# Parameter vectors loaded as rows and transposed on TensorE, with the next image's first two input transposes moved later

A Trainium2 kernel in raw Bass, reviewed for correctness before it was run.

## The reference

~~~python
import numpy as np
import jax
import jax.numpy as jnp
def _softmax(x, axis=-1):
    return jax.nn.softmax(x, axis=axis)
def _gelu(x):
    return jax.nn.gelu(x, approximate=True)
def _silu(x):
    return jax.nn.silu(x)
def _sigmoid(x):
    return jax.nn.sigmoid(x)
def _layernorm(x, axis=-1, eps=1e-5):
    m = jnp.mean(x, axis=axis, keepdims=True)
    v = jnp.var(x, axis=axis, keepdims=True)
    return (x - m) / jnp.sqrt(v + eps)
def _scatter_add(tgt, idx, src, axis=0):
    return tgt.at[idx].add(src)
def _segment_sum(src, seg, n):
    return jax.ops.segment_sum(src, seg, n)
kernel_name = 'mk_conv_seq_d1_conv_nhwc512_e2e14b'
def setup_inputs(seed: int = 0):
    np.random.seed(seed)
    _w = jnp.asarray
    def _rec_inputs():
        import jax
        import jax.numpy as jnp
        _gk = jax.random.key(seed)
        x = 7.22e-05 + 1 * jax.random.normal(jax.random.fold_in(_gk, 1), (16, 32, 32, 512), jnp.float32)
        return x
    x = _rec_inputs()
    def _L0_conv_setup():
        import jax, jax.numpy as jnp
        import numpy as np
        GROUPS = 32
        EPS = 0.001
        def group_norm(x, gamma, beta):
            B, H, W, C = x.shape
            g = GROUPS
            xg = x.reshape(B, H, W, g, C // g)
            mean = jnp.mean(xg, axis=(1, 2, 4), keepdims=True)
            var = jnp.var(xg, axis=(1, 2, 4), keepdims=True)
            xn = (xg - mean) * jax.lax.rsqrt(var + EPS)
            xn = xn.reshape(B, H, W, C)
            return xn * gamma + beta
        key = jax.random.key(seed)
        ks = jax.random.split(key, 8)
        B, H, W, C = (16, 32, 32, 512)
        s = C ** (-0.5)
        return {'x': jax.random.normal(ks[0], (B, H, W, C), jnp.float32), 'gamma': jnp.ones((C,), jnp.float32), 'beta': jnp.zeros((C,), jnp.float32), 'wq': jax.random.normal(ks[1], (C, C), jnp.float32) * s, 'bq': jnp.zeros((C,), jnp.float32), 'wk': jax.random.normal(ks[2], (C, C), jnp.float32) * s, 'bk': jnp.zeros((C,), jnp.float32), 'wv': jax.random.normal(ks[3], (C, C), jnp.float32) * s, 'bv': jnp.zeros((C,), jnp.float32), 'wp': jax.random.normal(ks[4], (C, C), jnp.float32) * s, 'bp': jnp.zeros((C,), jnp.float32), 'index': 0}
    _L0_conv_all = _L0_conv_setup()
    _L0_conv_in = {k: v for k, v in _L0_conv_all.items() if k in ('gamma', 'beta', 'wq', 'bq', 'wk', 'bk', 'wv', 'bv', 'wp', 'bp', )}
    del _L0_conv_all
    return {
        "x": x,
        "L0_conv_gamma": _L0_conv_in["gamma"],
        "L0_conv_beta": _L0_conv_in["beta"],
        "L0_conv_wq": _L0_conv_in["wq"],
        "L0_conv_bq": _L0_conv_in["bq"],
        "L0_conv_wk": _L0_conv_in["wk"],
        "L0_conv_bk": _L0_conv_in["bk"],
        "L0_conv_wv": _L0_conv_in["wv"],
        "L0_conv_bv": _L0_conv_in["bv"],
        "L0_conv_wp": _L0_conv_in["wp"],
        "L0_conv_bp": _L0_conv_in["bp"],
    }
def reference(x, L0_conv_gamma, L0_conv_beta, L0_conv_wq, L0_conv_bq, L0_conv_wk, L0_conv_bk, L0_conv_wv, L0_conv_bv, L0_conv_wp, L0_conv_bp):
    import jax
    import jax.numpy as jnp
    def _L0_conv_ref(x, gamma, beta, wq, bq, wk, bk, wv, bv, wp, bp, index):
        import jax, jax.numpy as jnp
        import numpy as np
        GROUPS = 32
        EPS = 0.001
        def group_norm(x, gamma, beta):
            B, H, W, C = x.shape
            g = GROUPS
            xg = x.reshape(B, H, W, g, C // g)
            mean = jnp.mean(xg, axis=(1, 2, 4), keepdims=True)
            var = jnp.var(xg, axis=(1, 2, 4), keepdims=True)
            xn = (xg - mean) * jax.lax.rsqrt(var + EPS)
            xn = xn.reshape(B, H, W, C)
            return xn * gamma + beta
        B, H, W, C = x.shape
        N = H * W
        residual = x
        xn = group_norm(x, gamma, beta)
        xf = xn.reshape(B, N, C)
        q = xf @ wq + bq
        k = xf @ wk + bk
        v = xf @ wv + bv
        scores = jnp.einsum('bnc,bmc->bnm', q, k) * C ** (-0.5)
        attn = jax.nn.softmax(scores, axis=-1)
        out = jnp.einsum('bnm,bmc->bnc', attn, v)
        out = out @ wp + bp
        return out.reshape(B, H, W, C) + residual
    def _gn(v, G=32, eps=1e-5):
        B_, H_, W_, C_ = v.shape
        g = v.reshape(B_, H_, W_, G, C_ // G)
        m = jnp.mean(g, axis=(1, 2, 4), keepdims=True)
        s = jnp.var(g, axis=(1, 2, 4), keepdims=True)
        return ((g - m) / jnp.sqrt(s + eps)).reshape(v.shape)
    def _ln_c(v, eps=1e-6):
        m = jnp.mean(v, axis=-1, keepdims=True)
        s = jnp.var(v, axis=-1, keepdims=True)
        return (v - m) / jnp.sqrt(s + eps)
    def _ln_t(v, eps=1e-5):
        m = jnp.mean(v, axis=-1, keepdims=True)
        s = jnp.var(v, axis=-1, keepdims=True)
        return (v - m) / jnp.sqrt(s + eps)
    def _to_tokens(v):
        B_, H_, W_, C_ = v.shape
        return v.reshape(B_, H_ * W_, C_)
    def _from_tokens(t, like):
        return t.reshape(like.shape)
    x = _L0_conv_ref(x, L0_conv_gamma, L0_conv_beta, L0_conv_wq, L0_conv_bq, L0_conv_wk, L0_conv_bk, L0_conv_wv, L0_conv_bv, L0_conv_wp, L0_conv_bp, 0)
    return x
_drawn_inputs = setup_inputs
def setup_inputs(seed=0):
    import zlib
    import numpy as np
    out = dict(_drawn_inputs(seed))
    spreads = {'L0_conv_gamma': (1.0, 0.2),
     'L0_conv_beta': (0.0, 0.1),
     'L0_conv_bq': (0.0, 0.8),
     'L0_conv_bk': (0.0, 0.8),
     'L0_conv_bv': (0.0, 0.1),
     'L0_conv_bp': (0.0, 0.1)}
    factors = {}
    for name, (base, spread) in spreads.items():
        noise = np.random.default_rng([zlib.crc32(name.encode()), seed]).standard_normal(out[name].shape)
        drawn = base * np.exp(spread * noise) if base else spread * noise
        out[name] = jnp.asarray(drawn.astype(out[name].dtype))
    for name, factor in factors.items():
        out[name] = (out[name] * factor).astype(out[name].dtype)
    return out
~~~

## The kernel before

This version passed the check below.

~~~python
import concourse.bass as bass
from concourse import mybir
from contextlib import ExitStack
FP32 = mybir.dt.float32
F32R = mybir.dt.float32r
ALU = mybir.AluOpType
ACT = mybir.ActivationFunctionType
AX = mybir.AxisListType
P = 128
BANK = 512
GROUPS = 32
EPS = 0.001
def group_norm_attention(nc, x, gamma, beta, wq, bq, wk, bk, wv, bv, wp, bp, out):
    B, H, W, C = x.shape
    N = H * W
    KC = C // P
    NT = N // P
    NH = N // BANK
    TH = NT // NH
    PG = P // (C // GROUPS)
    CG = C // GROUPS
    SCALE = float(C) ** -0.5
    assert C == BANK and N == 2 * BANK and NT % 2 == 0
    x_rows = x.rearrange("b h w c -> b (h w) c").rearrange("b (t p) c -> b p t c", p=P)
    out_rows = out.rearrange("b h w c -> b (h w) c").rearrange("b (t p) c -> b p t c", p=P)
    ctx = ExitStack()
    with ctx:
        def sb(name, shape, dt=FP32, where=ctx):
            return where.enter_context(nc.sbuf_tensor(name, shape, dt))
        def sem(name):
            return ctx.enter_context(nc.semaphore(name))
        ident = sb("ident", [P, P])
        ones = sb("ones", [P, P])
        group_avg = sb("group_avg", [P, P])
        gamma_c = sb("gamma_c", [P, KC])
        beta_c = sb("beta_c", [P, KC])
        bq_c = sb("bq_c", [P, KC])
        bk_c = sb("bk_c", [P, KC])
        bv_c = sb("bv_c", [P, KC])
        bv_wide = sb("bv_wide", [P, KC, P])
        bp_row = sb("bp_row", [1, C])
        minus_half = sb("minus_half", [P, KC])
        wk_bq = sb("wk_bq", [P, KC])
        wq_bk = sb("wq_bk", [P, KC])
        bqbk_part = sb("bqbk_part", [P, 1])
        bqbk = sb("bqbk", [P, 1])
        out_bias = sb("out_bias", [P, C])
        x_in = sb("x_in", [P, NT, C])
        x_res = sb("x_res", [P, NT, C])
        x_t = sb("x_t", [P, KC, N])
        xn_hi = sb("xn_hi", [P, KC, N], F32R)
        xn_lo = sb("xn_lo", [P, KC, N], F32R)
        a_hi = sb("a_hi", [P, KC, C], F32R)
        a_lo = sb("a_lo", [P, KC, C], F32R)
        m_hi = sb("m_hi", [P, KC, C], F32R)
        m_lo = sb("m_lo", [P, KC, C], F32R)
        prob = sb("prob", [P, N])
        pt_hi = sb("pt_hi", [P, NT, P], F32R)
        pt_lo = sb("pt_lo", [P, NT, P], F32R)
        bn = sb("bn", [P, KC, NH, 6])
        mv = sb("mv", [P, KC, 2])
        g_mean = sb("g_mean", [P, KC])
        dev = sb("dev", [P, KC])
        g_var = sb("g_var", [P, KC])
        rstd = sb("rstd", [P, KC])
        scale_c = sb("scale_c", [P, KC])
        shift_c = sb("shift_c", [P, KC])
        row_w = sb("row_w", [P, KC])
        row_p = sb("row_p", [P, KC])
        row_s = sb("row_s", [P, 1])
        row_0 = sb("row_0", [P, 1])
        row_junk = sb("row_junk", [P, C])
        row_x = sb("row_x", [P, NT])
        row = sb("row", [P, NT])
        row_scaled = sb("row_scaled", [P, NT])
        top = sb("top", [P, NT])
        top_neg = sb("top_neg", [P, NT])
        exp_bias = sb("exp_bias", [P, NT])
        total = sb("total", [P, NT])
        total_inv = sb("total_inv", [P, NT])
        with ExitStack() as setup:
            w_q, w_k, w_v, w_p = (sb(n, [P, KC, C], where=setup) for n in ("w_q", "w_k", "w_v", "w_p"))
            wq_t, wk_t, wv_t = (sb(n, [P, KC, C], where=setup) for n in ("wq_t", "wk_t", "wv_t"))
        t_hi = sb("t_hi", [P, KC, N], F32R)
        t_lo = sb("t_lo", [P, KC, N], F32R)
        v_hi = sb("v_hi", [P, NT, C], F32R)
        v_lo = sb("v_lo", [P, NT, C], F32R)
        psum = ctx.enter_context(nc.psum_tensor("psum", [P, 8, BANK], FP32))
        scores = psum[:, 0:2, :].rearrange("p b n -> p (b n)")
        pt_ps = psum[:, 2:4, :]
        o_ps = psum[:, 4, :]
        work = [psum[:, 5, :], psum[:, 6, :]]
        stat = psum[:, 7, :]
        s_wload = [sem(f"w_loaded{i}") for i in range(4)]
        s_small = sem("small_loaded")
        s_const = sem("constants_made")
        s_set = sem("setup_product_done")
        s_wt = sem("setup_weight_read")
        s_seth = sem("setup_hi_ready")
        s_setr = sem("setup_bank_read")
        s_setv = sem("setup_vector_step")
        s_x = [sem(f"x_half{h}_loaded") for h in range(NH)]
        s_res = sem("residual_ready")
        s_row = sem("row_terms_ready")
        s_work = sem("work_bank_full")
        s_free = sem("work_bank_read")
        s_hi = sem("hi_part_ready")
        s_stin = sem("stat_input_ready")
        s_stat = sem("stat_bank_full")
        s_sv = sem("stat_step")
        s_rv = sem("row_step")
        s_rp = sem("row_product_done")
        s_pw_in = sem("variance_ready")
        s_pw = sem("rstd_ready")
        s_norm = sem("chunk_normed")
        s_xh = sem("xn_hi_ready")
        s_xl = sem("xn_lo_ready")
        s_s = sem("scores_done")
        s_top = sem("top_ready")
        s_topn = sem("top_neg_ready")
        s_eb = sem("exp_bias_ready")
        s_p = sem("prob_ready")
        s_pt = sem("pt_bank_full")
        s_pth = sem("pt_hi_ready")
        s_ptl = sem("pt_lo_ready")
        s_o = sem("o_done")
        s_ti = sem("total_inv_ready")
        s_y = sem("out_tile_ready")
        s_st = [sem(f"out_tile{i}_stored") for i in range(NT)]
        block = ctx.enter_context(nc.Block())
        def use_x(n, i):
            return n * 3 * NT + i
        def use_t(n, c):
            return n * 3 * NT + NT + c
        def use_v(n, m):
            return n * 3 * NT + 2 * NT + m
        SET_WQ, SET_WK, SET_A, SET_WV, SET_M, SET_VEC, SET_BIAS = (0, KC, 2 * KC, 3 * KC, 4 * KC, 5 * KC, 5 * KC + 1)
        def weight_use(u):
            return u < SET_A or SET_WV <= u < SET_M
        def reads(u):
            return sum(weight_use(v) == weight_use(u) for v in range(u + 1))
        STAT_STEPS = 7
        @block.sync
        def _(sp):
            for h in range(NH):
                sp.dma_start(x_in[:, h * TH:(h + 1) * TH, :],
                             x_rows[0, :, h * TH:(h + 1) * TH, :]).then_inc(s_x[h], 16)
            for w, dst, s in ((wq, w_q, 0), (wk, w_k, 1), (wv, w_v, 2), (wp, w_p, 3)):
                sp.dma_start(dst[:], w.rearrange("(k p) n -> p k n", p=P)).then_inc(s_wload[s], 16)
            def image(b, more):
                if more:
                    sp.wait_ge(s_row, b + 1)
                    sp.wait_ge(s_res, b * NT + NT)
                    for h in range(NH):
                        sp.dma_start(x_in[:, h * TH:(h + 1) * TH, :],
                                     x_rows[b + 1, :, h * TH:(h + 1) * TH, :]).then_inc(s_x[h], 16)
                for i in range(NT):
                    sp.wait_ge(s_y, b * NT + i + 1)
                    sp.dma_start(out_rows[b, :, i, :], x_res[:, i, :]).then_inc(s_st[i], 16)
            if B > 1:
                with sp.Fori(0, B - 1) as b:
                    image(b, True)
            image(B - 1, False)
            for i in range(NT):
                sp.wait_ge(s_st[i], 16 * B)
        @block.gpsimd
        def _(pool):
            nc.gpsimd.memset(ones[:], 1.0).then_inc(s_const, 1)
            nc.gpsimd.memset(group_avg[:], 1.0 / CG).then_inc(s_const, 1)
            nc.gpsimd.memset(minus_half[:], -0.5).then_inc(s_const, 1)
            pool.wait_ge(s_const, 3)
            nc.gpsimd.affine_select(out=ident[:], in_=ones[:], compare_op=ALU.is_equal, fill=0.0, base=0,
                                    pattern=[[-1, P]], channel_multiplier=1).then_inc(s_const, 1)
            g = group_avg[:].rearrange("p (g c) -> p g c", c=CG)
            nc.gpsimd.affine_select(out=g, in_=g, compare_op=ALU.is_ge, fill=0.0, base=0,
                                    pattern=[[-CG, PG], [0, CG]], channel_multiplier=1).then_inc(s_const, 1)
            pool.wait_ge(s_const, 5)
            nc.gpsimd.affine_select(out=g, in_=g, compare_op=ALU.is_ge, fill=0.0, base=CG - 1,
                                    pattern=[[CG, PG], [0, CG]], channel_multiplier=-1).then_inc(s_const, 1)
            def root(n):
                pool.wait_ge(s_pw_in, n + 1)
                nc.gpsimd.tensor_tensor(rstd[:], g_var[:], minus_half[:], ALU.pow).then_inc(s_pw, 1)
            root(0)
            pool.wait_ge(s_setr, reads(SET_BIAS))
            def image(b, more):
                for i in range(NT):
                    pool.wait_ge(s_x[i // TH], b * 16 + 16)
                    pool.wait_ge(s_st[i], b * 16)
                    nc.gpsimd.tensor_tensor(x_res[:, i, :], x_in[:, i, :], out_bias[:],
                                            ALU.add).then_inc(s_res, 1)
                if more:
                    root(b + 1)
            if B > 1:
                with pool.Fori(0, B - 1) as b:
                    image(b, True)
            image(B - 1, False)
        @block.scalar
        def _(act):
            for src, dst in ((gamma, gamma_c), (beta, beta_c), (bq, bq_c), (bk, bk_c), (bv, bv_c)):
                act.dma_start(dst[:], src.rearrange("(k p) -> p k", p=P),
                              allow_slow_non_contiguous=True).then_inc(s_small, 16)
            act.dma_start(bp_row[:], bp.rearrange("(o c) -> o c", o=1)).then_inc(s_small, 16)
            def tile_exp(b, i):
                act.wait_ge(s_eb, b * NT + i + 1)
                nc.scalar.activation(prob[:], scores, ACT.Exp, bias=exp_bias[:, i:i + 1], scale=SCALE,
                                     accum_out=total[:, i:i + 1]).then_inc(s_p, 1)
            def xn_split(n, first=0, end=KC):
                for k in range(first, end):
                    act.wait_ge(s_norm, n * KC + k + 1)
                    nc.scalar.activation(xn_hi[:, k, :], x_t[:, k, :], ACT.Copy).then_inc(s_xh, 1)
            def t_hi_part(n, c):
                h, j = c // KC, c % KC
                act.wait_ge(s_work, use_t(n, c) + 1)
                nc.scalar.activation(t_hi[:, j, h * BANK:(h + 1) * BANK], work[use_t(0, c) % 2], ACT.Identity,
                                     bias=wk_bq[:, j:j + 1]).then_inc(s_hi, 1)
            def pt_hi_part(b, i):
                for g in range(2):
                    act.wait_ge(s_pt, b * 2 * NT + 2 * i + g + 1)
                    nc.scalar.activation(pt_hi[:, g * KC:(g + 1) * KC, :].rearrange("p m n -> p (m n)"),
                                         pt_ps[:, g, :], ACT.Copy).then_inc(s_pth, 1)
            def weight_copies(u0, dst):
                for j in range(KC):
                    act.wait_ge(s_set, u0 + j + 1)
                    nc.scalar.activation(dst[:, j, :], psum[:, (u0 + j) % 4, :], ACT.Copy).then_inc(s_wt, 1)
            def setup_hi_parts(u0, dst):
                for k in range(KC):
                    act.wait_ge(s_set, u0 + k + 1)
                    nc.scalar.activation(dst[:, k, :], psum[:, (u0 + k) % 4, :], ACT.Copy).then_inc(s_seth, 1)
            weight_copies(SET_WQ, wq_t)
            weight_copies(SET_WK, wk_t)
            setup_hi_parts(SET_A, a_hi)
            weight_copies(SET_WV, wv_t)
            xn_split(0)
            setup_hi_parts(SET_M, m_hi)
            act.wait_ge(s_setr, reads(SET_VEC))
            t_hi_part(0, 0)
            def image(b, more):
                for c in range(1, NT):
                    t_hi_part(b, c)
                for m in range(NT):
                    if m == NT - 1:
                        tile_exp(b, 0)
                    act.wait_ge(s_work, use_v(b, m) + 1)
                    nc.scalar.activation(v_hi[:, m, :], work[use_v(0, m) % 2], ACT.Copy).then_inc(s_hi, 1)
                for i in range(1, NT):
                    pt_hi_part(b, i - 1)
                    if i == NT - 1 and more:
                        act.wait_ge(s_s, b * NT + NT)
                        xn_split(b + 1, 0, 2)
                    tile_exp(b, i)
                if more:
                    xn_split(b + 1, 2, KC)
                pt_hi_part(b, NT - 1)
                if more:
                    t_hi_part(b + 1, 0)
            if B > 1:
                with act.Fori(0, B - 1) as b:
                    image(b, True)
            image(B - 1, False)
        @block.vector
        def _(dve):
            def lo_part(dst, src, hi, signal):
                nc.vector.tensor_tensor(dst, src, hi.bitcast(FP32), ALU.subtract).then_inc(signal, 1)
            def x_evict(n, i):
                dve.wait_ge(s_work, use_x(n, i) + 1)
                nc.vector.tensor_copy(x_t[:, :, i * P:(i + 1) * P],
                                      work[use_x(0, i) % 2].rearrange("p (k n) -> p k n", k=KC)).then_inc(s_free, 1)
            def half_stats(n, h):
                dve.wait_ge(s_free, use_x(n, (h + 1) * TH - 1) + 1)
                for k in range(KC):
                    last = nc.vector.bn_stats(bn[:, k, h, :], x_t[:, k, h * BANK:(h + 1) * BANK])
                last.then_inc(s_sv, 1)
            def channel_stats(n):
                for k in range(KC):
                    last = nc.vector.bn_aggr(mv[:, k, :], bn[:, k, :, :].rearrange("p h s -> p (h s)"))
                last.then_inc(s_stin, 1)
            def group_variance(n):
                dve.wait_ge(s_stin, n * 4 + 1)
                dve.wait_ge(s_stat, n * 4 + 1)
                nc.vector.tensor_copy(g_mean[:], stat[:, 0:KC])
                nc.vector.tensor_tensor(dev[:], mv[:, :, 0], stat[:, 0:KC], ALU.subtract).then_inc(s_sv, 1)
                dve.wait_ge(s_sv, n * STAT_STEPS + 3)
                nc.vector.tensor_tensor(dev[:], dev[:], dev[:], ALU.mult).then_inc(s_sv, 1)
                dve.wait_ge(s_sv, n * STAT_STEPS + 4)
                nc.vector.tensor_tensor(dev[:], dev[:], mv[:, :, 1], ALU.add).then_inc(s_stin, 1)
            def norm(n):
                dve.wait_ge(s_stat, n * 4 + 2)
                nc.vector.tensor_scalar(g_var[:], stat[:, 0:KC], EPS, None, ALU.add).then_inc(s_pw_in, 1)
                dve.wait_ge(s_pw, n + 1)
                nc.vector.tensor_tensor(scale_c[:], rstd[:], gamma_c[:], ALU.mult).then_inc(s_sv, 1)
                dve.wait_ge(s_sv, n * STAT_STEPS + 5)
                nc.vector.tensor_tensor(dev[:], g_mean[:], scale_c[:], ALU.mult).then_inc(s_sv, 1)
                dve.wait_ge(s_sv, n * STAT_STEPS + 6)
                nc.vector.tensor_tensor(shift_c[:], beta_c[:], dev[:], ALU.subtract).then_inc(s_sv, 1)
                dve.wait_ge(s_sv, n * STAT_STEPS + 7)
                for k in range(KC):
                    nc.vector.tensor_scalar(x_t[:, k, :], x_t[:, k, :], scale_c[:, k:k + 1], shift_c[:, k:k + 1],
                                            ALU.mult, ALU.add).then_inc(s_norm, 1)
            def xn_lo_parts(n):
                for k in range(KC):
                    dve.wait_ge(s_xh, n * KC + k + 1)
                    lo_part(xn_lo[:, k, :], x_t[:, k, :], xn_hi[:, k, :], s_xl)
            def t_lo_part(n, c):
                h, j = c // KC, c % KC
                dve.wait_ge(s_hi, n * 2 * NT + c + 1)
                at = (slice(None), j, slice(h * BANK, (h + 1) * BANK))
                nc.vector.scalar_tensor_tensor(out=t_lo[at], in0=work[use_t(0, c) % 2], scalar=wk_bq[:, j:j + 1],
                                               in1=t_hi[at].bitcast(FP32), op0=ALU.add,
                                               op1=ALU.subtract).then_inc(s_free, 1)
            ROW_STEPS = 3
            def row_sums(n):
                nc.vector.tensor_tensor(row_w[:], scale_c[:], wq_bk[:], ALU.mult).then_inc(s_rv, 1)
                nc.vector.tensor_tensor(row_p[:], shift_c[:], wq_bk[:], ALU.mult).then_inc(s_rv, 1)
                dve.wait_ge(s_rv, n * ROW_STEPS + 2)
                nc.vector.reduce_sum(row_s[:], row_p[:], AX.X).then_inc(s_stin, 1)
            def row_spread(n):
                dve.wait_ge(s_stat, n * 4 + 3)
                nc.vector.tensor_tensor(row_0[:], bqbk[:], stat[:, 0:1], ALU.add)
                for k in range(KC):
                    last = nc.vector.tensor_scalar(row_junk[:, k * P:(k + 1) * P], ident[:], row_w[:, k:k + 1],
                                                   None, ALU.mult)
                last.then_inc(s_stin, 1)
            def row_term(n, i):
                if i == 0:
                    dve.wait_ge(s_stat, n * 4 + 4)
                dve.wait_ge(s_rp, n * NT + i)
                nc.vector.tensor_tensor_reduce(out=row_junk[:], in0=x_in[:, i, :], in1=stat, scale=1.0,
                                               scalar=0.0, op0=ALU.mult, op1=ALU.add,
                                               accum_out=row_x[:, i:i + 1]).then_inc(s_rp, 1)
            def row_finish(n):
                dve.wait_ge(s_rp, n * NT + NT)
                nc.vector.tensor_scalar(row[:], row_x[:], row_0[:], None, ALU.add).then_inc(s_rv, 1)
                dve.wait_ge(s_rv, n * ROW_STEPS + 3)
                nc.vector.tensor_scalar(row_scaled[:], row[:], SCALE, None, ALU.mult).then_inc(s_row, 1)
            def pt_lo_part(b, i):
                for g in range(2):
                    dve.wait_ge(s_pth, b * 2 * NT + 2 * i + g + 1)
                    part = slice(g * KC, (g + 1) * KC)
                    lo_part(pt_lo[:, part, :].rearrange("p m n -> p (m n)"), pt_ps[:, g, :],
                            pt_hi[:, part, :].rearrange("p m n -> p (m n)"), s_ptl)
            def tile_top(b, i):
                dve.wait_ge(s_s, b * NT + i + 1)
                nc.vector.reduce_max(top[:, i:i + 1], scores, AX.X).then_inc(s_top, 1)
                dve.wait_ge(s_top, b * NT + i + 1)
                nc.vector.tensor_scalar(top_neg[:, i:i + 1], top[:, i:i + 1], row[:, i:i + 1], -SCALE,
                                        ALU.add, ALU.mult).then_inc(s_topn, 1)
                dve.wait_ge(s_topn, b * NT + i + 1)
                nc.vector.tensor_scalar(exp_bias[:, i:i + 1], top_neg[:, i:i + 1], row_scaled[:, i:i + 1], None,
                                        ALU.add).then_inc(s_eb, 1)
            def tile_out(b, i):
                dve.wait_ge(s_p, b * NT + i + 1)
                nc.vector.reciprocal(total_inv[:, i:i + 1], total[:, i:i + 1]).then_inc(s_ti, 1)
                dve.wait_ge(s_o, b * NT + i + 1)
                dve.wait_ge(s_res, b * NT + i + 1)
                dve.wait_ge(s_ti, b * NT + i + 1)
                nc.vector.scalar_tensor_tensor(out=x_res[:, i, :], in0=o_ps, scalar=total_inv[:, i:i + 1],
                                               in1=x_res[:, i, :], op0=ALU.mult, op1=ALU.add).then_inc(s_y, 1)
            def setup_lo_parts(u0, hi, lo):
                for k in range(KC):
                    dve.wait_ge(s_seth, reads(u0 + k))
                    lo_part(lo[:, k, :], psum[:, (u0 + k) % 4, :], hi[:, k, :], s_setr)
            dve.wait_ge(s_small, 16 * 6)
            dve.wait_ge(s_const, 6)
            for k in range(KC):
                nc.vector.tensor_scalar(bv_wide[:, k, :], ones[:], bv_c[:, k:k + 1], None, ALU.mult).then_inc(s_setv, 1)
            nc.vector.tensor_tensor(dev[:], bq_c[:], bk_c[:], ALU.mult).then_inc(s_setv, 1)
            dve.wait_ge(s_setv, KC + 1)
            nc.vector.reduce_sum(bqbk_part[:], dev[:], AX.X).then_inc(s_setv, 1)
            for i in range(NT):
                x_evict(0, i)
                if i % TH == TH - 1:
                    half_stats(0, i // TH)
            dve.wait_ge(s_sv, NH)
            channel_stats(0)
            group_variance(0)
            norm(0)
            setup_lo_parts(SET_A, a_hi, a_lo)
            xn_lo_parts(0)
            setup_lo_parts(SET_M, m_hi, m_lo)
            dve.wait_ge(s_set, SET_VEC + 1)
            vec = psum[:, SET_VEC % 4, :]
            nc.vector.tensor_copy(wk_bq[:], vec[:, 0:KC]).then_inc(s_setv, 1)
            nc.vector.tensor_copy(wq_bk[:], vec[:, KC:2 * KC]).then_inc(s_setv, 1)
            nc.vector.tensor_copy(bqbk[:], vec[:, 2 * KC:2 * KC + 1]).then_inc(s_setr, 1)
            dve.wait_ge(s_set, SET_BIAS + 1)
            nc.vector.tensor_copy(out_bias[:], psum[:, SET_BIAS % 4, :]).then_inc(s_setr, 1)
            t_lo_part(0, 0)
            def image(b, more):
                row_sums(b)
                for c in range(1, NT):
                    t_lo_part(b, c)
                    if c == 1:
                        row_spread(b)
                    if c >= 4:
                        row_term(b, c - 4)
                for m in range(NT):
                    if m == NT - 2:
                        row_finish(b)
                        tile_top(b, 0)
                    dve.wait_ge(s_hi, b * 2 * NT + NT + m + 1)
                    lo_part(v_lo[:, m, :], work[use_v(0, m) % 2], v_hi[:, m, :], s_free)
                    if m < NT // 2:
                        row_term(b, NT // 2 + m)
                for i in range(NT):
                    if more and i == 5:
                        dve.wait_ge(s_sv, (b + 1) * STAT_STEPS + NH)
                    if i >= 2:
                        tile_out(b, i - 2)
                    if more and i == 5:
                        channel_stats(b + 1)
                    if i >= 1:
                        pt_lo_part(b, i - 1)
                    if i >= 1:
                        tile_top(b, i)
                    if more:
                        if i < NT // 2:
                            x_evict(b + 1, 2 * i)
                            x_evict(b + 1, 2 * i + 1)
                        if i == 1:
                            half_stats(b + 1, 0)
                        if i == 4:
                            half_stats(b + 1, 1)
                        if i == 5:
                            group_variance(b + 1)
                        if i == 6:
                            norm(b + 1)
                if more:
                    xn_lo_parts(b + 1)
                tile_out(b, NT - 2)
                pt_lo_part(b, NT - 1)
                if more:
                    t_lo_part(b + 1, 0)
                tile_out(b, NT - 1)
            if B > 1:
                with dve.Fori(0, B - 1) as b:
                    image(b, True)
            image(B - 1, False)
        @block.tensor
        def _(pe):
            def product(dst, pairs, xn_ready=None):
                for n, (s_hi_, s_lo_, m_hi_, m_lo_) in enumerate(pairs):
                    if xn_ready is not None:
                        pe.wait_ge(s_xl, xn_ready * KC + n + 1)
                    nc.tensor.matmul(dst, s_hi_, m_hi_, start=n == 0, stop=False)
                    nc.tensor.matmul(dst, s_hi_, m_lo_, start=False, stop=False)
                    last = nc.tensor.matmul(dst, s_lo_, m_hi_, start=False, stop=n == len(pairs) - 1)
                return last
            def chunk(c):
                return slice(c * P, (c + 1) * P)
            def setup_bank(u):
                if u >= 4:
                    pe.wait_ge(s_wt if weight_use(u - 4) else s_setr, reads(u - 4))
                return psum[:, u % 4, :]
            def weight_transpose(u0, w, loaded):
                pe.wait_ge(loaded, 16)
                for j in range(KC):
                    bank = setup_bank(u0 + j)
                    for k in range(KC):
                        last = nc.tensor.transpose(bank[:, chunk(k)], w[:, k, chunk(j)], ident[:])
                    last.then_inc(s_set, 1)
            def weight_product(u0, left, right):
                for k in range(KC):
                    bank = setup_bank(u0 + k)
                    if k == 0:
                        pe.wait_ge(s_wt, reads(u0 - 1))
                    for j in range(KC):
                        last = nc.tensor.matmul(bank, left[:, j, chunk(k)], right[:, j, :],
                                                start=j == 0, stop=j == KC - 1)
                    last.then_inc(s_set, 1)
            def work_bank(use, parity):
                pe.wait_ge(s_free, use - 1)
                return work[parity % 2]
            def x_transpose(n, i):
                use = use_x(n, i)
                if i % TH == 0:
                    pe.wait_ge(s_x[i // TH], n * 16 + 16)
                bank = work[i % 2] if isinstance(n, int) and n == 0 and i < 2 else work_bank(use, i)
                for k in range(KC):
                    last = nc.tensor.transpose(bank[:, chunk(k)], x_in[:, i, chunk(k)], ident[:])
                last.then_inc(s_work, 1)
            def group_sum(n, step, rhs):
                pe.wait_ge(s_stin, n * 4 + step + 1)
                nc.tensor.matmul(stat[:, 0:KC], group_avg[:], rhs, start=True, stop=True).then_inc(s_stat, 1)
            def t_chunk(n, c):
                h, j = c // KC, c % KC
                tokens = slice(h * BANK, (h + 1) * BANK)
                dst = work_bank(use_t(n, c), use_t(0, c))
                product(dst, [(a_hi[:, k, chunk(j)], a_lo[:, k, chunk(j)], xn_hi[:, k, tokens], xn_lo[:, k, tokens])
                              for k in range(KC)], xn_ready=n if c == 0 else None).then_inc(s_work, 1)
            def v_tile(n, m):
                dst = work_bank(use_v(n, m), use_v(0, m))
                product(dst, [(xn_hi[:, k, chunk(m)], xn_lo[:, k, chunk(m)], m_hi[:, k, :], m_lo[:, k, :])
                              for k in range(KC)]).then_inc(s_work, 1)
            def score_tile(b, i):
                if i == 0:
                    pe.wait_ge(s_free, use_v(b, 0))
                for h in range(NH):
                    tokens = slice(h * BANK, (h + 1) * BANK)
                    last = product(scores[:, tokens], [(t_hi[:, k, chunk(i)], t_lo[:, k, chunk(i)],
                                                        xn_hi[:, k, tokens], xn_lo[:, k, tokens]) for k in range(KC)])
                last.then_inc(s_s, 1)
            def prob_transpose(b, i):
                pe.wait_ge(s_p, b * NT + i + 1)
                for m in range(NT):
                    last = nc.tensor.transpose(pt_ps[:, m // KC, chunk(m % KC)], prob[:, chunk(m)], ident[:])
                    if m % KC == KC - 1:
                        last.then_inc(s_pt, 1)
            def out_tile(b, i):
                if i == 0:
                    pe.wait_ge(s_free, use_v(b, NT - 1) + 1)
                pe.wait_ge(s_y, b * NT + i)
                for m in range(NT):
                    if m % KC == 0:
                        pe.wait_ge(s_ptl, b * 2 * NT + 2 * i + m // KC + 1)
                    nc.tensor.matmul(o_ps, pt_hi[:, m, :], v_hi[:, m, :], start=m == 0, stop=False)
                    nc.tensor.matmul(o_ps, pt_hi[:, m, :], v_lo[:, m, :], start=False, stop=False)
                    last = nc.tensor.matmul(o_ps, pt_lo[:, m, :], v_hi[:, m, :], start=False, stop=m == NT - 1)
                last.then_inc(s_o, 1)
            pe.wait_ge(s_const, 6)
            for i in range(NT):
                x_transpose(0, i)
            weight_transpose(SET_WQ, w_q, s_wload[0])
            weight_transpose(SET_WK, w_k, s_wload[1])
            group_sum(0, 0, mv[:, :, 0])
            weight_product(SET_A, wq_t, wk_t)
            group_sum(0, 1, dev[:])
            weight_transpose(SET_WV, w_v, s_wload[2])
            pe.wait_ge(s_wload[3], 16)
            weight_product(SET_M, wv_t, w_p)
            bank = setup_bank(SET_VEC)
            pe.wait_ge(s_setv, KC + 2)
            for n, (w_t, vec) in enumerate(((wk_t, bq_c), (wq_t, bk_c))):
                for k in range(KC):
                    for j in range(KC):
                        nc.tensor.matmul(bank[:, n * KC + k:n * KC + k + 1], w_t[:, j, chunk(k)], vec[:, j:j + 1],
                                         start=j == 0, stop=j == KC - 1)
            nc.tensor.matmul(bank[:, 2 * KC:2 * KC + 1], ones[:], bqbk_part[:], start=True, stop=True).then_inc(s_set, 1)
            bank = setup_bank(SET_BIAS)
            for j in range(KC):
                nc.tensor.matmul(bank, bv_wide[:, j, :], w_p[:, j, :], start=j == 0, stop=False)
            nc.tensor.matmul(bank, ones[0:1, :], bp_row[:], start=False, stop=True).then_inc(s_set, 1)
            pe.wait_ge(s_setr, reads(SET_M + KC - 1))
            t_chunk(0, 0)
            def image(b, more):
                for c in range(1, NT):
                    t_chunk(b, c)
                    if c == 1:
                        pe.wait_ge(s_stin, b * 4 + 3)
                        nc.tensor.matmul(stat[:, 0:1], ones[:], row_s[:], start=True, stop=True).then_inc(s_stat, 1)
                    if c == 3:
                        pe.wait_ge(s_stin, b * 4 + 4)
                        nc.tensor.matmul(stat, ones[:], row_junk[:], start=True, stop=True).then_inc(s_stat, 1)
                for m in range(NT):
                    if m == NT - 2:
                        score_tile(b, 0)
                    v_tile(b, m)
                for i in range(NT):
                    if i >= 1:
                        prob_transpose(b, i - 1)
                        score_tile(b, i)
                    if more:
                        if i < NT // 2:
                            x_transpose(b + 1, 2 * i)
                            x_transpose(b + 1, 2 * i + 1)
                        if i == 5:
                            group_sum(b + 1, 0, mv[:, :, 0])
                        if i == 6:
                            group_sum(b + 1, 1, dev[:])
                    if i >= 1:
                        out_tile(b, i - 1)
                prob_transpose(b, NT - 1)
                if more:
                    t_chunk(b + 1, 0)
                out_tile(b, NT - 1)
            if B > 1:
                with pe.Fori(0, B - 1) as b:
                    image(b, True)
            image(B - 1, False)
_INS = ["x"] + ["L0_conv_" + n for n in ("gamma", "beta", "wq", "bq", "wk", "bk", "wv", "bv", "wp", "bp")]
def kernel(**inputs):
    import numpy as _np
    import concourse.bacc as _bacc
    from concourse.bass_utils import run_bass_kernel_spmd as _run
    nc = _bacc.Bacc("TRN2", target_bir_lowering=False, num_devices=1)
    arrays, args = {}, []
    for name in _INS:
        a = _np.ascontiguousarray(inputs[name])
        arrays[f"in_{name}_dram"] = a
        args.append(nc.dram_tensor(f"in_{name}_dram", a.shape, mybir.dt.from_np(a.dtype), kind="ExternalInput").ap())
    args.append(nc.dram_tensor("out_dram", inputs["x"].shape, FP32, kind="ExternalOutput").ap())
    group_norm_attention(nc, *args)
    r = _run(nc, [arrays], core_ids=[0])
    return r.results[0]["out_dram"]
~~~

## The change

The five per-channel vectors were loaded with element-strided DMAs. They are now loaded as contiguous rows into `vec_rows`, turned by one TensorE transpose into spare columns of the statistics bank, and copied to `vec_cols`, so VectorE can begin evicting image 0 without waiting for the small loads. In the image loop, the first two transposes and evictions of the next image move from trip 0 to trip 1, between `prob_transpose(b, 0)` and `score_tile(b, 1)`. There they fill TensorE time while softmax work proceeds.

~~~diff
--- before.py
+++ after.py
@@ -31,13 +31,11 @@
             return ctx.enter_context(nc.semaphore(name))
         ident = sb("ident", [P, P])
         ones = sb("ones", [P, P])
         group_avg = sb("group_avg", [P, P])
-        gamma_c = sb("gamma_c", [P, KC])
-        beta_c = sb("beta_c", [P, KC])
-        bq_c = sb("bq_c", [P, KC])
-        bk_c = sb("bk_c", [P, KC])
-        bv_c = sb("bv_c", [P, KC])
+        vec_rows = sb("vec_rows", [5 * KC, P])
+        vec_cols = sb("vec_cols", [P, 5 * KC])
+        gamma_c, beta_c, bq_c, bk_c, bv_c = (vec_cols[:, n * KC:(n + 1) * KC] for n in range(5))
         bv_wide = sb("bv_wide", [P, KC, P])
         bp_row = sb("bp_row", [1, C])
         minus_half = sb("minus_half", [P, KC])
         wk_bq = sb("wk_bq", [P, KC])
@@ -60,8 +58,9 @@
         bn = sb("bn", [P, KC, NH, 6])
         mv = sb("mv", [P, KC, 2])
         g_mean = sb("g_mean", [P, KC])
         dev = sb("dev", [P, KC])
+        bq_bk = sb("bq_times_bk", [P, KC])
         g_var = sb("g_var", [P, KC])
         rstd = sb("rstd", [P, KC])
         scale_c = sb("scale_c", [P, KC])
         shift_c = sb("shift_c", [P, KC])
@@ -92,8 +91,9 @@
         work = [psum[:, 5, :], psum[:, 6, :]]
         stat = psum[:, 7, :]
         s_wload = [sem(f"w_loaded{i}") for i in range(4)]
         s_small = sem("small_loaded")
+        s_vec = sem("vectors_transposed")
         s_const = sem("constants_made")
         s_set = sem("setup_product_done")
         s_wt = sem("setup_weight_read")
         s_seth = sem("setup_hi_ready")
@@ -195,11 +195,10 @@
                     image(b, True)
             image(B - 1, False)
         @block.scalar
         def _(act):
-            for src, dst in ((gamma, gamma_c), (beta, beta_c), (bq, bq_c), (bk, bk_c), (bv, bv_c)):
-                act.dma_start(dst[:], src.rearrange("(k p) -> p k", p=P),
-                              allow_slow_non_contiguous=True).then_inc(s_small, 16)
+            for n, vec in enumerate((gamma, beta, bq, bk, bv)):
+                act.dma_start(vec_rows[n * KC:(n + 1) * KC, :], vec.rearrange("(k p) -> k p", p=P)).then_inc(s_small, 16)
             act.dma_start(bp_row[:], bp.rearrange("(o c) -> o c", o=1)).then_inc(s_small, 16)
             def tile_exp(b, i):
                 act.wait_ge(s_eb, b * NT + i + 1)
                 nc.scalar.activation(prob[:], scores, ACT.Exp, bias=exp_bias[:, i:i + 1], scale=SCALE,
@@ -286,13 +285,13 @@
             def norm(n):
                 dve.wait_ge(s_stat, n * 4 + 2)
                 nc.vector.tensor_scalar(g_var[:], stat[:, 0:KC], EPS, None, ALU.add).then_inc(s_pw_in, 1)
                 dve.wait_ge(s_pw, n + 1)
-                nc.vector.tensor_tensor(scale_c[:], rstd[:], gamma_c[:], ALU.mult).then_inc(s_sv, 1)
+                nc.vector.tensor_tensor(scale_c[:], rstd[:], gamma_c, ALU.mult).then_inc(s_sv, 1)
                 dve.wait_ge(s_sv, n * STAT_STEPS + 5)
                 nc.vector.tensor_tensor(dev[:], g_mean[:], scale_c[:], ALU.mult).then_inc(s_sv, 1)
                 dve.wait_ge(s_sv, n * STAT_STEPS + 6)
-                nc.vector.tensor_tensor(shift_c[:], beta_c[:], dev[:], ALU.subtract).then_inc(s_sv, 1)
+                nc.vector.tensor_tensor(shift_c[:], beta_c, dev[:], ALU.subtract).then_inc(s_sv, 1)
                 dve.wait_ge(s_sv, n * STAT_STEPS + 7)
                 for k in range(KC):
                     nc.vector.tensor_scalar(x_t[:, k, :], x_t[:, k, :], scale_c[:, k:k + 1], shift_c[:, k:k + 1],
                                             ALU.mult, ALU.add).then_inc(s_norm, 1)
@@ -358,23 +357,24 @@
             def setup_lo_parts(u0, hi, lo):
                 for k in range(KC):
                     dve.wait_ge(s_seth, reads(u0 + k))
                     lo_part(lo[:, k, :], psum[:, (u0 + k) % 4, :], hi[:, k, :], s_setr)
-            dve.wait_ge(s_small, 16 * 6)
-            dve.wait_ge(s_const, 6)
-            for k in range(KC):
-                nc.vector.tensor_scalar(bv_wide[:, k, :], ones[:], bv_c[:, k:k + 1], None, ALU.mult).then_inc(s_setv, 1)
-            nc.vector.tensor_tensor(dev[:], bq_c[:], bk_c[:], ALU.mult).then_inc(s_setv, 1)
-            dve.wait_ge(s_setv, KC + 1)
-            nc.vector.reduce_sum(bqbk_part[:], dev[:], AX.X).then_inc(s_setv, 1)
             for i in range(NT):
                 x_evict(0, i)
                 if i % TH == TH - 1:
                     half_stats(0, i // TH)
             dve.wait_ge(s_sv, NH)
             channel_stats(0)
             group_variance(0)
+            dve.wait_ge(s_vec, 1)
+            nc.vector.tensor_copy(vec_cols[:], stat[:, BANK - 5 * KC:]).then_inc(s_setv, 1)
+            dve.wait_ge(s_setv, 1)
             norm(0)
+            for k in range(KC):
+                nc.vector.tensor_scalar(bv_wide[:, k, :], ones[:], bv_c[:, k:k + 1], None, ALU.mult).then_inc(s_setv, 1)
+            nc.vector.tensor_tensor(bq_bk[:], bq_c, bk_c, ALU.mult).then_inc(s_setv, 1)
+            dve.wait_ge(s_setv, KC + 2)
+            nc.vector.reduce_sum(bqbk_part[:], bq_bk[:], AX.X).then_inc(s_setv, 1)
             setup_lo_parts(SET_A, a_hi, a_lo)
             xn_lo_parts(0)
             setup_lo_parts(SET_M, m_hi, m_lo)
             dve.wait_ge(s_set, SET_VEC + 1)
@@ -409,12 +409,15 @@
                     if more and i == 5:
                         channel_stats(b + 1)
                     if i >= 1:
                         pt_lo_part(b, i - 1)
+                    if i == 1 and more:
+                        x_evict(b + 1, 0)
+                        x_evict(b + 1, 1)
                     if i >= 1:
                         tile_top(b, i)
                     if more:
-                        if i < NT // 2:
+                        if 1 <= i < NT // 2:
                             x_evict(b + 1, 2 * i)
                             x_evict(b + 1, 2 * i + 1)
                         if i == 1:
                             half_stats(b + 1, 0)
@@ -518,8 +521,10 @@
                 last.then_inc(s_o, 1)
             pe.wait_ge(s_const, 6)
             for i in range(NT):
                 x_transpose(0, i)
+            pe.wait_ge(s_small, 16 * 6)
+            nc.tensor.transpose(stat[:, BANK - 5 * KC:], vec_rows[:], ident[0:5 * KC, 0:5 * KC]).then_inc(s_vec, 1)
             weight_transpose(SET_WQ, w_q, s_wload[0])
             weight_transpose(SET_WK, w_k, s_wload[1])
             group_sum(0, 0, mv[:, :, 0])
             weight_product(SET_A, wq_t, wk_t)
@@ -527,9 +532,9 @@
             weight_transpose(SET_WV, w_v, s_wload[2])
             pe.wait_ge(s_wload[3], 16)
             weight_product(SET_M, wv_t, w_p)
             bank = setup_bank(SET_VEC)
-            pe.wait_ge(s_setv, KC + 2)
+            pe.wait_ge(s_setv, KC + 3)
             for n, (w_t, vec) in enumerate(((wk_t, bq_c), (wq_t, bk_c))):
                 for k in range(KC):
                     for j in range(KC):
                         nc.tensor.matmul(bank[:, n * KC + k:n * KC + k + 1], w_t[:, j, chunk(k)], vec[:, j:j + 1],
@@ -556,11 +561,14 @@
                     v_tile(b, m)
                 for i in range(NT):
                     if i >= 1:
                         prob_transpose(b, i - 1)
+                        if i == 1 and more:
+                            x_transpose(b + 1, 0)
+                            x_transpose(b + 1, 1)
                         score_tile(b, i)
                     if more:
-                        if i < NT // 2:
+                        if 1 <= i < NT // 2:
                             x_transpose(b + 1, 2 * i)
                             x_transpose(b + 1, 2 * i + 1)
                         if i == 5:
                             group_sum(b + 1, 0, mv[:, :, 0])
~~~

## The check

The check is the build for the chip, then a run in the instruction-level simulator with its race detector on. The run must end, and the outputs must be finite and agree with the reference within bounds. The ways it can end:

A. it passes
B. a data race: two accesses to the same memory (SBUF, PSUM or DRAM) that nothing orders, a PSUM bank conflict among them
C. a semaphore race: a wait that different increments can meet, or an increment or clear that is not ordered with a wait and can change what the wait sees
D. deadlock or hang: instructions wait on each other for ever, whether the build finds the cycle, the simulator stops, or the run times out
E. NaN or inf turns up in an output or on the way
F. wrong values: finite, but they differ from the reference by more than the check allows
G. a read of memory that was never written or still holds another tile's data, or an access out of bounds
H. the build refuses the kernel: no space, an operand or instruction that the hardware rules do not allow, or a check of the builder such as low-precision accumulation
I. the chip stops the program with an error

## The review, before the run

**Bank 7 (`stat`), the riskiest place.** The bank has a new writer and a new reader.
- TensorE writes columns 492..511 with `nc.tensor.transpose(stat[:, BANK - 5 * KC:], ...)`, which raises `s_vec`.
- `group_sum(0, 0)` then writes columns 0..3 from the same engine. Its `start=True` clears written-bits but not data, so the transposed vectors survive.
- VectorE reads them with `nc.vector.tensor_copy(vec_cols[:], stat[:, BANK - 5 * KC:])`, behind `dve.wait_ge(s_vec, 1)`. The transpose-to-copy edge is sound.

The next TensorE write to the bank is `group_sum(0, 1, dev[:])`, which waits only for `s_stin` >= 2. The second increment is on the last instruction of `group_variance(0)`, and the new copy is issued after it. Once `s_stin` is 2, TensorE may write columns 0..3 of bank 7 while VectorE reads columns 492..511 of the same bank in all four quadrants.

No other edge closes this:
- The copy raises `s_setv`, which TensorE first waits on at `pe.wait_ge(s_setv, KC + 3)`, much later.
- Before `group_sum(0, 1)`, `weight_product(SET_A)` waits on `s_wt` alone, which ScalarE raises.
- The first `s_setr` wait comes after `group_sum(0, 1)`, in `weight_transpose(SET_WV)`.
- The VectorE wait for `s_stat` 2 is inside `norm(0)`, after the copy, so it does not order the copy before the write.

The columns are disjoint. The Trainium skill's PSUM page makes the hazard one of bank and quadrant, with disjoint columns still colliding. TensorE probably spends many microseconds in `weight_product(SET_A)`, so the two may not overlap in time, but that is luck and not order. In the earlier version every `stat` read came before the `s_stin` increment that releases the next write.

**`s_setv` counts.** Copy 1, `bv_wide` 4, `bq_bk` 1, `reduce_sum` 1: total 7. The waits are 1, `KC + 2` = 6 and `KC + 3` = 7, and all match. The later `wk_bq` and `wq_bk` increments need `s_set` from after the TensorE wait, so they cannot meet it early.

**Removed VectorE waits.** `s_const` and `s_small` are no longer awaited there. `ones` and `ident` are ordered through TensorE: it waits for `s_const` 6 before the transposes that raise `s_work`. The row loads and `bp_row` are covered by `pe.wait_ge(s_small, 16 * 6)`, the full total of six DMAs.

**Transpose shapes.** `vec_rows` is [20, 128], the identity slice is [20, 20] and the output is [128, 20] fp32. Rows 4n..4n+3 become columns 4n..4n+3, matching the `gamma_c` to `bv_c` slices. All 20 rows are written. The [P, 1] slices used as scalars and moving operands remain fp32.

**`dev` and `bq_bk`.** The bias product has its own tile, so it no longer touches `dev`. `norm(0)` rewrites `dev` only after `s_stat` 2, when TensorE has read it.

**Image loop.** TensorE order at trip 1 is probability transpose 0, x0, x1, score 1, x2, x3, output 0. VectorE order is `pt_lo_part` 0, evict 0 and 1, `tile_top` 1, evict 2 and 3, `half_stats`. The orders agree.
- Uses of the work banks stay in sequence. x0 waits for `s_free` >= 24(b+1)-1, met by the last-but-one V eviction. x2 needs evict 0, which precedes `tile_top`.
- The x load needs `s_row` and `s_res`, neither of which depends on trip 1. No cycle was found.
- `scores` is rewritten only after `s_p` for tile 0, through `prob_transpose`.
- `s_sv` still advances 7 per image.

**Space.** About 204 KB per partition against roughly 208 KiB usable. The setup overlay is unchanged.

**Numerics.** fp32 transposes only move data, as the existing input transposes do.

The place to trust least is the `vec_cols` copy after `group_variance(0)`. It fails if the detector treats a PSUM bank as the unit of conflict, and passes if it compares only bytes or actual overlap.

A 0.23, B 0.68, C 0.02, D 0.02, E 0.01, F 0.01, G 0.01, H 0.02, I 0.00

Forecast: B

## The result

The version failed with a data race.

~~~text
PsumBankConflict: PSUM bank conflict (core 0): PE WRITE(psum) and the earlier DVE READ(psum) both use PSUM bank 7, partitions 0-31, and nothing orders them: the earlier instruction is DVE instruction #25 and engine PE is only synchronized with DVE instructions through #24. Two engines may not access one 2048-byte PSUM bank within the same 32-partition quadrant at the same time, reads included and whether or not their bytes overlap (here partitions 0-127 on DVE and 0-127 on PE): the bank is one single-ported RAM per partition and the hardware does not arbitrate. On trn2 the NEFF runs to completion and NRT reports TRAINIUM_NC_ERROR_TYPE_PSUM_COLLISION (NRT_EXEC_COMPLETED_WITH_ERR, code 1004), a colliding read can return corrupted data and a colliding Activation or DVE write is mostly dropped; measured for every pairing of a PE write, an Activation read or write and a DVE read or write in one block, clean across quadrants and across banks. Order the two with a semaphore wait, or put them on different banks. (neuron-cc's scheduler fences such pairs, in a pass concourse does not run; Tile serializes the accesses to each PSUM bank.)
Prior Instruction I-626 : DVE TensorCopy wait:S[vectors_transposed]>=1 out=[dt.float32@vec_cols_set:[[20, 128], [1, 20]]] in=[dt.float32@psum_set+4076:[[4096, 128], [1, 20]]]  update:S[setup_vector_step]++1
Current Instruction I-1354 :  PE Matmult wait:S[stat_input_ready]>=2 out=[dt.float32@psum_set+3584:[[4096, 128], [1, 4]]] in=[dt.float32@dev_set:[[4, 128], [1, 4]], dt.float32@group_avg_set:[[128, 128], [1, 128]]] start_tensor_calc=True stop_tensor_calc=True tile_size=(128, 128) tile_position=(0, 0)  update:S[stat_bank_full]++1
~~~

## The repair

A later version passed the same check. Against the failing version:

~~~diff
--- before.py
+++ after.py
@@ -366,7 +366,7 @@
             channel_stats(0)
             group_variance(0)
             dve.wait_ge(s_vec, 1)
-            nc.vector.tensor_copy(vec_cols[:], stat[:, BANK - 5 * KC:]).then_inc(s_setv, 1)
+            nc.vector.tensor_copy(vec_cols[:], o_ps[:, 0:5 * KC]).then_inc(s_setv, 1)
             dve.wait_ge(s_setv, 1)
             norm(0)
             for k in range(KC):
@@ -522,10 +522,10 @@
             pe.wait_ge(s_const, 6)
             for i in range(NT):
                 x_transpose(0, i)
-            pe.wait_ge(s_small, 16 * 6)
-            nc.tensor.transpose(stat[:, BANK - 5 * KC:], vec_rows[:], ident[0:5 * KC, 0:5 * KC]).then_inc(s_vec, 1)
             weight_transpose(SET_WQ, w_q, s_wload[0])
             weight_transpose(SET_WK, w_k, s_wload[1])
+            pe.wait_ge(s_small, 16 * 6)
+            nc.tensor.transpose(o_ps[:, 0:5 * KC], vec_rows[:], ident[0:5 * KC, 0:5 * KC]).then_inc(s_vec, 1)
             group_sum(0, 0, mv[:, :, 0])
             weight_product(SET_A, wq_t, wk_t)
             group_sum(0, 1, dev[:])
~~~

## Which parts matter

Each of these was run through the same check:

- only the part of the repair at lines 369 to 369 (from `nc.vector.tensor_copy(vec_cols[:], stat[:, BANK - 5 * KC:]).then_inc(s`) of the failing version: read memory that it had not written, or went out of bounds ("RuntimeError: Attempt to read data for psum tensor psum (id: 1) accessed memory that's uninitialized")
- only the part of the repair at lines 525 to 529 (from `pe.wait_ge(s_small, 16 * 6)`) of the failing version: read memory that it had not written, or went out of bounds ("RuntimeError: Attempt to read data for psum tensor psum (id: 1) accessed memory that's uninitialized")

## Why

The fault is a missing edge between two engines on PSUM bank 7, the `stat` bank. The change put the transposed parameter vectors into that bank's last 20 columns. It also added a VectorE read of them, `nc.vector.tensor_copy(vec_cols[:], stat[:, BANK - 5 * KC:])`.

The read is ordered after its own producer by `dve.wait_ge(s_vec, 1)`. Nothing orders it before TensorE's next write to the bank, `group_sum(0, 1, dev[:])`. That matmul waits only for `s_stin` >= 2. The second `s_stin` increment is on the last instruction of `group_variance(0)`, and the copy is issued after that instruction.

The message's numbers fit a count of VectorE's compute instructions. There are 8 evictions, 8 `bn_stats`, 4 `bn_aggr` and 4 instructions in `group_variance(0)`, which makes 24. The copy is #25. TensorE, having waited for `stat_input_ready` >= 2, knows VectorE "through #24".

The addresses fit as well. The read starts at element 4076 = 7 × 512 + 492, and the write starts at 3584 = 7 × 512 and covers four columns. The bytes are disjoint, but the bank and the partitions are shared.

No other semaphore helps:

- The copy raises `s_setv`, and TensorE first waits on that at `pe.wait_ge(s_setv, KC + 3)`, after `weight_product(SET_M, wv_t, w_p)`.
- Before `group_sum(0, 1)`, `weight_product(SET_A, wq_t, wk_t)` waits only on `s_wt`, which ScalarE raises.

The earlier version had no such read. Its VectorE reads of `stat` in `group_variance` all preceded the increment that lets the next group sum start.

The repair changes the destination and the source together to `o_ps[:, 0:5 * KC]`, which is bank 4. Setup products use banks 0 to 3, the `work` banks are 5 and 6, and `stat` is 7. Bank 4 therefore has no other TensorE writer until `out_tile(0, 0)`. That comes long after TensorE's wait for `s_setv` >= 7, which includes the copy's increment. The pair is now ordered or on different banks, so this is a cure and not a silenced check.

The two runs of parts show that both halves are needed together. With only the copy changed, VectorE reads bank 4, which nothing has written. With only the transpose changed, VectorE reads columns 492 to 511 of bank 7, which nothing has written. Each run stopped on uninitialised PSUM, so neither tests the race by itself.

The second half also moves `pe.wait_ge(s_small, 16 * 6)` and the transpose behind the two weight transposes. By the code this adds no edge between the copy and `group_sum(0, 1)`, so it has no part in curing the conflict. It lets weight transposes start without waiting for the small loads. No run separates the move from the change of bank.

A smaller repair would be `pe.wait_ge(s_setv, 1)` before `group_sum(0, 1, dev[:])`, keeping bank 7 (not run). The copy does not depend on that matmul, so the wait closes no cycle.

The moved image-loop transposes and evictions, the `bq_bk` tile and the new `s_setv` counts are untouched by the repair and passed with it. The evidence does not show whether the two accesses overlap in time.

## On a chip

It could do harm. The Trainium skill's PSUM page states that TensorE and VectorE on one bank and quadrant at once raise `PSUM_COLLISION` even at disjoint columns, with status 1004, and that colliding reads mostly get wrong data, in a smaller share of the elements for small footprints. The read here carries gamma, beta, bq, bk and bv. Whether this read and this write meet in time on a chip is not shown by any run.

## The review in hindsight

The review was right in letter and cause. The deciding step was to look past the producer edge to the next writer of the same bank: "The second increment is on the last instruction of `group_variance(0)`, and the new copy is issued after it." It then checked the remaining TensorE waits (`s_wt`, `s_setr`, `s_setv`) and found that none reaches the copy before `group_sum(0, 1)`. It also treated the bank and quadrant as the unit of conflict, and the message confirms this.

Its remark that the two may not overlap because of `weight_product(SET_A)` was rightly called luck. The doubt it stated there was whether the detector counts banks, or compares only bytes or actual overlap.

## What to carry to other kernels

When spare columns of a PSUM bank are borrowed for a new value, order the new read against the next access by another engine to any column of that bank within the same 32-partition quadrant, as well as against its own producer. An increment that releases the next writer covers only instructions issued up to the one that carries it, so a read added after that instruction is not protected by it. Check that the next user of that bank and quadrant is ordered after the read, for example because the bank is otherwise idle until a point already ordered after it, or by a wait on the read's own completion placed before that next use.
